# A change to a kernel

A Trainium2 kernel in raw Bass. Each change is traced through the code before it is run; then its result is given, and at the end why.

## The inputs

The reference program's inputs, by name, type and shape:

~~~text
L0_attn_x: float32 [16, 256, 128]
L0_attn_Wq: float32 [128, 128]
L0_attn_bq: float32 [128]
L0_attn_Wk: float32 [128, 128]
L0_attn_bk: float32 [128]
L0_attn_Wv: float32 [128, 128]
L0_attn_bv: float32 [128]
L0_attn_Wo: float32 [128, 128]
L0_attn_bo: float32 [128]
L0_ffn_norm1_w: float32 [128]
L0_ffn_norm2_w: float32 [128]
L0_ffn_wq: float32 [128, 128]
L0_ffn_wk: float32 [128, 128]
L0_ffn_wv: float32 [128, 128]
L0_ffn_wo: float32 [128, 128]
L0_ffn_router_w: float32 [128, 8]
L0_ffn_sh_gate: float32 [128, 256]
L0_ffn_sh_up: float32 [128, 256]
L0_ffn_sh_down: float32 [256, 128]
L0_ffn_e_gate: float32 [8, 128, 256]
L0_ffn_e_up: float32 [8, 128, 256]
L0_ffn_e_down: float32 [8, 256, 128]
L1_attn_W: float32 [400, 128]
L1_ffn_router_w: float32 [8, 128]
L1_ffn_router_b: float32 [8]
L1_ffn_experts_inter: float32 [7, 128, 512]
L1_ffn_experts_out: float32 [7, 512, 128]
~~~

## The kernel

This version passes the check below. Parts that the changes do not touch are left out, as marked.

~~~python
import functools
from collections import namedtuple
from contextlib import ExitStack
import concourse.bass as bass
from concourse import mybir
import numpy as np
F32 = mybir.dt.float32
F16 = mybir.dt.float16
BF16 = mybir.dt.bfloat16
I32 = mybir.dt.int32
U32 = mybir.dt.uint32
ALU = mybir.AluOpType
# ... lines 13 to 15 left out
P = 128
NB, S, D = 16, 256, 128
NT = NB * S
NTILE = NT // P
TC = S // P
H, DH = 16, 8
NG, NJ = 4, 4
# ... lines 23 to 26 left out
EPS_RMS = 1e-6
# ... lines 28 to 68 left out
        self.eng, self.sem, self.per, self.b, self.k = eng, sem, per, b, 0
# ... lines 70 to 74 left out
    def also(self, ins):
        self.k += 1
        ins.then_inc(self.sem, 1)
    def skip_to(self, k):
        self.k = k
        return self
# ... lines 81 to 113 left out
        elif k in (3, 9):
            lk(dve.tensor_reduce(two, sc, AX.X, ALU.max))
        elif k in (4, 10):
# ... lines 117 to 159 left out
SOFT_STEPS = 2 * NB
SOFT_BYTES = 34 * 1024
WEIGHTED_BYTES = 12 * 6 * P * 4
SHIFT_LAST = 31
# ... lines 164 to 166 left out
SOFT_AT = {"T": -43, "QK": -37, "V": -31, "PR": 46, "MXb": 2, "OTb": 29, "MXa": -8, "YT": 43, "OTa": 22}
# ... lines 168 to 171 left out
def soft_layers(nc, region, take, X, XB, cst, QK, Vx, weights, experts, split, down_w, arriving, loaded, w, cstb,
                lg, ratio, dram):
    NU, NS, NPT = H // 2, H, 8
    NPART, LIFT_FROM = 2 * (NE + 1), 4
    STEPS = range(-3, SOFT_STEPS)
    with ExitStack() as ctx:
# ... lines 178 to 181 left out
        def sem(name):
            return take(f"{name}S")
# ... lines 184 to 188 left out
        mv = sb("mv", [P, TC, 2], F32)
        ve = sb("ve", [P, 3, TC], F32)
        rs = sb("rs", [P, 3, TC], F32)
# ... lines 192 to 207 left out
        nm = sb("nm", [8, 2, S], F16)
        full = {n: sem(f"full_{n}") for n in BANK_A + BANK_B}
# ... lines 210 to 215 stand in the diff
        s_max = sem("s_max")
        s_sh = [sem(f"s_sh{a}") for a in range(2)]
# ... lines 218 to 232 left out
        def held_before(name, t):
            ring = BANK_B if name in BANK_B else BANK_A
            place = 24 * t + SOFT_AT[name]
# ... lines 236 to 242 left out
        def rows_of(tile, b):
            return [tile[:, b * TC + c, :] for c in range(TC)]
        def reach(eng, sem, count):
            if count > 0:
                eng.wait_ge(sem, count)
# ... lines 248 to 252 left out
        def sync(sp, guests):
            def shift(t, a):
                reach(sp, free["MXb" if a else "MXa"], t + 1)
                sp.dma_start(QK[SHIFT_LAST:P:32, t % 3, 2 * a:2 * a + 2, 0, :], nm[:, a, :]).then_inc(s_sh[a], 16)
            def spread(t, groups):
                reach(sp, free["QK"], t + 1)
                reach(sp, s_st, NS * (t - 2))
                for g in groups:
                    reach(sp, s_qk[g], 48 * t)
                    for c, (q, k) in enumerate(SPREAD):
                        sp.dma_start(QK[c:P:4, t % 3, g, :, :],
                                     HL[32 * g:32 * g + 32, t % 3, q:k + 1:k - q, :]).then_inc(s_qk[g], 16)
# ... lines 265 to 285 left out
        def gpsimd(pool, guests):
# ... lines 287 to 289 left out
            def normalized(t):
                kind, b = t // NB, t % NB
                pool.wait_ge(s_ln, 5 * t + 5)
                used = slice(0, 1 + 2 * kind)
                pool.tensor_tensor(rs[:, used, :], ve[:, used, :], half[:, used, :], ALU.pow).then_inc(s_y, 1)
                pool.wait_ge(s_y, 2 * t + 1)
# ... lines 296 to 308 stand in the diff
                pool.tensor_tensor(halves[1], whole, halves[0], ALU.subtract).then_inc(s_late, 1)
# ... lines 310 to 368 left out
            def high(t):
                reach(act, full["QK"], t + 1)
                ps = bank("QK").rearrange("p (a s) -> p a s", a=2)
                if t == 0:
                    act.wait_ge(loaded.s_bias, 80)
                if t < NB:
                    for k, name in enumerate(("bq", "bk")):
                        last = act.activation(HL[:, t % 3, 2 * k, :], ps[:, k, :], ACT.Identity,
                                              bias=weights[0][name][:, 0:1])
                else:
                    last = act.activation(HL[:, t % 3, 0:3:2, :], ps, ACT.Copy)
                last.then_inc(s_hi, 1)
# ... lines 381 to 444 left out
        def take_out(dve, t):
            kind, b = t // NB, t % NB
            dve.wait_ge(full["PR"], t + 1)
            ps = spaced("PR", t)
            if kind == 0:
                reach(dve, s_post, 3 * b)
# ... lines 451 to 457 stand in the diff
                for c in range(TC):
                    n = b * TC + c
                    last = dve.scalar_tensor_tensor(lg[:, n, :], lg[:, n, :], ratio[:, n:n + 1], ps[:, c, D:D + NE],
                                                    ALU.mult, ALU.add)
                last.then_inc(free["PR"], 1)
# ... lines 463 to 468 left out
        def vector(dve, guests):
            def moments(t):
                kind, b = t // NB, t % NB
# ... lines 472 to 476 left out
                for c in range(TC):
                    dve.bn_stats(stats[:, c, :], rows_of(X, b)[c]).then_inc(s_ln, 1)
                for c in range(TC):
                    dve.wait_ge(s_ln, 5 * t + c + 1)
                    dve.bn_aggr(mv[:, c, :], stats[:, c, :]).then_inc(s_ln, 1)
# ... lines 482 to 498 left out
            def post_moments(b):
                dve.wait_ge(free["PR"], b + 1)
# ... lines 501 to 689 left out
def power_layer(nc, low, weighted_in, top, take, X, cst, cstb, QK, Vx, w, Y, chosen, router, bias, yd, wi, wo, gated, dram):
    NU, NE, NA, NW, WD, WU = H // 2, 4, 4, 12, 4 * P, 6 * P
    EXPERTS, EARLY, END = 7, (NB - 3) * TC, NB - 1
    STEPS, AGAIN, EARLY_CS = range(NB + 5), 2, 2
    UNITS = gated.UNITS
# ... lines 695 to 700 left out
        def sem(name):
            return take(f"{name}P")
# ... lines 703 to 708 left out
        ve = sb("ve", [P, TC], F32)
# ... lines 710 to 712 left out
        mv = sb("mv", [P, TC, 2], F32)
        rs = sb("rs", [P, TC], F32)
# ... lines 715 to 744 left out
        free = {n: sem(f"free_{n}") for n in POWER_A + POWER_B}
# ... lines 746 to 748 left out
        s_y = sem("s_y")
# ... lines 750 to 806 left out
        def reach(eng, sem, count):
            if count > 0:
                eng.wait_ge(sem, count)
# ... lines 810 to 829 left out
        def spread(sp, t):
            reach(sp, free["QK"], t + 1)
            reach(sp, s_S, NU * (t - 2))
            if t == 0:
                sp.wait_ge(s_zero, 9)
            for g in range(NG):
                reach(sp, s_qk[g], 48 * t)
                for c, (q, k) in enumerate(SPREAD):
                    sp.dma_start(QK[c:P:4, t % 3, g, :, :],
                                 HL[32 * g:32 * g + 32, t % 3, q:k + 1:k - q, :]).then_inc(s_qk[g], 16)
        def spread_decays(sp, t):
            reach(sp, s_decay, NU * (t - 1))
            reach(sp, s_m, 96 * t)
            for k, (done, count) in enumerate(((s_part, t + 1), (s_rest, 2 * t + 1), (s_rest, 2 * t + 2))):
                sp.wait_ge(done, count)
                for role in range(2):
                    sp.dma_start(M[3 * role + k:P:32, t % 2, :, role, :], parts[:, k, :]).then_inc(s_m, 16)
# ... lines 847 to 931 left out
        def high(act, t):
            reach(act, full["QK"], t + 1)
            act.activation(HL[:, t % 3, 0:3:2, :], bank("QK").rearrange("p (a s) -> p a s", a=2), ACT.Copy)\
               .then_inc(s_hi, 1)
# ... lines 936 to 986 left out
            def out_root(t):
                act.wait_ge(s_lp, 4 * t + 4)
                reach(act, s_tmp, 2 * t)
                act.activation(lv[:, 1, :], pmv[:, :, 1], ACT.Ln, bias=eps[:, 1:2]).then_inc(s_prs, 1)
                act.wait_ge(s_prs, 2 * t + 1)
                act.activation(prs[:], lv[:, 1, :], ACT.Exp, scale=-0.5).then_inc(s_prs, 1)
# ... lines 993 to 1078 left out
            dve.tensor_tensor(HL[:, t % 3, 1:4:2, :], bank("QK").rearrange("p (a s) -> p a s", a=2),
                              HL[:, t % 3, 0:3:2, :], ALU.subtract).then_inc(free["QK"], 1)
# ... lines 1081 to 1083 left out
            dve.tensor_tensor(rest[:], bank("CS", t)[0:H, 0:S], parts[:, 0, :], ALU.subtract).then_inc(free["CS"], 1)
# ... lines 1085 to 1107 left out
                dve.scalar_tensor_tensor(lg[:], x, 0.0, ge[:], ALU.min, ALU.subtract).then_inc(free["V"], 1)
# ... lines 1109 to 1421 left out
        def sem(name):
            return take(name)
        names = ["wq0", "wk0", "wv0", "wo0", "wq2", "wk2", "wv2"]
        rows = region("rows", [P, len(names), D], F32)
        gates = region("gates", [H + NE, D], F32)
# ... lines 1427 to 1439 left out
        def sync(sp):
            for k, src in enumerate([dram["L0_attn_Wq"], dram["L0_attn_Wk"], dram["L0_attn_Wv"], dram["L0_attn_Wo"]]):
                sp.dma_start(rows[:, k, :], src).then_inc(s_rows, 16)
            xt = dram["L0_attn_x"].rearrange("b (c p) d -> p (b c) d", p=P)
            for k, (at, to) in enumerate(zip(arriving.CHUNKS, arriving.CHUNKS[1:])):
                sp.dma_start(X[:, at:to, :], xt[:, at:to, :]).then_inc(arriving.s_x[k], 16)
                if k == 0:
                    sp.dma_start(rows[:, 4:7, :], dram["L1_attn_W"][0:3 * D, :].rearrange("(a p) d -> p a d", a=3))\
                        .then_inc(s_rows, 16)
            for k, name in enumerate(["L0_ffn_wq", "L0_ffn_wk", "L0_ffn_wv"]):
                sp.dma_start(arriving.flat[:, k, :], dram[name]).then_inc(arriving.s_flat, 16)
            sp.dma_start(weights[1]["wo"][:, 0:D], dram["L0_ffn_wo"]).then_inc(arriving.s_flat, 16)
            sp.dma_start(arriving.route0[:], dram["L0_ffn_router_w"]).then_inc(arriving.s_flat, 16)
            sp.dma_start(w["norm2"][:], dram["L0_ffn_norm2_w"].rearrange("(d a) -> d a", a=1)).then_inc(arriving.s_flat, 16)
            sp.dma_start(arriving.norm[:, 0:1], dram["L0_ffn_norm1_w"].rearrange("(d a) -> d a", a=1))\
                .then_inc(arriving.s_flat, 16)
        def scalar(act):
            act.dma_start(cst[:], dram["constants"]).then_inc(s_rows, 16)
            act.dma_start(gates[0:H, :], dram["L1_attn_W"][3 * D:3 * D + H, :]).then_inc(s_rows, 16)
            act.dma_start(gates[H:H + NE, :], dram["L1_ffn_router_w"]).then_inc(s_rows, 16)
            for dst, name in ((weights[0]["bq"], "L0_attn_bq"), (weights[0]["bk"], "L0_attn_bk"), (bias_v, "L0_attn_bv")):
                act.dma_start(dst[:], dram[name].rearrange("(d a) -> d a", a=1)).then_inc(s_bias, 16)
            act.dma_start(bias_o[:], dram["L0_attn_bo"].rearrange("(a d) -> a d", a=1)).then_inc(s_bias, 16)
            act.dma_start(bias_r[:], dram["L1_ffn_router_b"].rearrange("(a e) -> a e", a=1)).then_inc(s_bias, 16)
            act.wait_ge(s_zero, 2)
            for k in range(3):
                act.dma_start(QK[SHIFT_LAST:P:32, k, :, 1, :], ones[:]).then_inc(s_one, 16)
# ... lines 1467 to 1472 left out
        def tensor(pe):
            pe.wait_ge(s_rows, 128)
            for k in range(len(names)):
                pe.transpose(turned[:, k, 0:P], rows[:, k, :], cst[:, 0:P]).then_inc(s_turned, 1)
            pe.transpose(turned[:, 7, 0:H + NE], gates[:], cst[0:H + NE, 0:H + NE]).then_inc(s_turned, 1)
# ... lines 1478 to 1484 left out
        def vector(dve):
            for k, name in enumerate(("wq", "wk", "wv", "wo")):
                dve.wait_ge(s_turned, k + 1)
                dve.tensor_copy(weights[0][name][:], turned[:, k, 0:P]).then_inc(s_set, 1)
            dve.wait_ge(s_turned, 8)
            dve.tensor_copy(weights[2]["wv"][:, 0:D], turned[:, 6, 0:P]).then_inc(s_set, 1)
            dve.wait_ge(s_bias, 80)
            dve.tensor_scalar(spread_v[:], cst[:, C_TRI + P:C_TRI + 2 * P], bias_v[:, 0:1], None, ALU.mult)\
               .then_inc(s_set, 1)
            dve.tensor_copy(weights[2]["wv"][:, D:D + H].rearrange("p (j a k) -> p a j k", j=NJ, a=2),
                            turned[:, 7, 0:H].rearrange("p (a j k) -> p a j k", j=NJ, a=2))
            dve.tensor_copy(w["router1"][:], turned[:, 7, H:H + NE]).then_inc(s_set, 1)
            for k, name in ((4, "wq"), (5, "wk")):
                for a in range(2):
                    dst = weights[2][name][:, 64 * a:64 * a + 64].rearrange("p (k j d) -> p j k d", k=2, j=NJ)
                    src = turned[:, k, 64 * a:64 * a + 64].rearrange("p (j k d) -> p j k d", k=2, j=NJ)
                    dve.tensor_copy(dst[:, 1:NJ, :, :], src[:, 0:NJ - 1, :, :])
                    last = dve.tensor_copy(dst[:, 0, :, :], src[:, NJ - 1, :, :])
                last.then_inc(s_set, 1)
            dve.wait_ge(s_turned, 9)
            dve.tensor_copy(weights[0]["bo"][:], turned[:, 0, 0:D]).then_inc(s_set, 1)
            dve.wait_ge(s_turned, 10)
            dve.tensor_copy(w["bias1"][:], turned[:, 1, 0:NE]).then_inc(s_set, 1)
# ... lines 1508 to 1523 left out
def route(nc, region, cst, chosen, idx_in, idx_out, pick, noop, yd, od):
    T, LATE, BY_ACT, TAIL = NTILE, slice(NTILE - 3 * TC, NTILE), 17, 8
    QUADS = (T - TAIL) // 4
    with ExitStack() as ctx:
# ... lines 1528 to 1530 left out
        def sem(name):
            return take(f"t{name}1")
# ... lines 1533 to 1556 left out
        part = sb("part", [P, 2, 2 * T], I32)
        place = sb("place", [P, 2, 2 * T])
# ... lines 1559 to 1566 left out
        ps = ctx.enter_context(nc.psum_tensor("tps", [P, 2, 512], F32))
        block = ctx.enter_context(nc.Block())
        HALF, FOURTH = T, T // 2
# ... lines 1570 to 1661 left out
        def _(pe):
            count = ps[:, 0, 0:T * NE].rearrange("p (t e) -> p t e", e=NE)
# ... lines 1664 to 1683 left out
            pe.matmul(count[:, T - TAIL:T, :], ahead[:], mask[:, T - TAIL:T, :], start=False, stop=True).then_inc(s_p, 1)
# ... lines 1685 to 1694 left out
                                 found[:, t, :, :].rearrange("p a n -> p (a n)"), start=(n == 0), stop=(n == 2 * T - 1))
            last.then_inc(s_p, 1)
# ... lines 1697 to 1703 stand in the diff
                   "UNITS SHARED SORTED TURNED EARLY s_rank ranked s_sg s_prod s_up s_down s_lo s_acc s_out s_sum stores")
def gated_layer(nc, big, small, temps, got_late, hTf, sg, prod, take, X, XB, cst, split, down_w, norm, lg, soft,
                tables, results):
    NBLK, TB, EX, FC = 8, 4, NE + 1, F0 // P
    NPART = len(MOE_PARTS)
    first_block = [sum(MOE_PARTS[:h]) for h in range(NPART + 1)]
    tiles = [range(TB * first_block[h], TB * first_block[h + 1]) for h in range(NPART)]
    groups = [groups_of(h) for h in range(NPART)]
    first_group = [sum(groups[:h]) for h in range(NPART + 1)]
# ... lines 1713 to 1719 stand in the diff
    ORDER = []
    for h, run in enumerate(MOE_RUNS):
        begun = sum(MOE_RUNS[:h])
        ORDER += [("shared", i) for i in range(begun, begun + run)]
# ... lines 1724 to 1726 left out
    at_sorted = [ORDER.index(("sorted", s)) for s in range(SORTED)]
    TURNING = [(kind, i if kind == "sorted" else i // 2) for kind, i in ORDER if kind == "sorted" or i % 2 == 0]
    TURNED = len(TURNING)
    def turn_of(n):
        kind, i = ORDER[n]
        return TURNING.index((kind, i if kind == "sorted" else i // 2))
    def turned_at(n):
        kind, i = ORDER[n]
        return turn_of(n) if kind == "sorted" or i % 2 == 0 else None
    with ExitStack() as ctx:
        def sem(name):
            return take(f"g{name}")
# ... lines 1739 to 1747 left out
        square, zero = got[:, 0, 0, :, :], got[:, 0, 1, :, :]
        idx = [at(small, f"idx{h}", [P, 2, len(tiles[h])], U32) for h in range(NPART)]
        W = at(small, "W", [P, 2, NTILE])
        ms = at(small, "ms", [P, TB])
        irs = at(small, "irs", [P, NTILE])
        half = at(small, "half", [P, TB])
# ... lines 1754 to 1759 stand in the diff
        c8 = [P, WIDEST, NE]
        pr = [at(temps, f"pr{h}", [P, len(tiles[h]), NE]) for h in range(NPART)]
# ... lines 1762 to 1775 left out
        place = at(temps, "place", [P, 2, WIDEST])
# ... lines 1777 to 1786 left out
        up_ps = ctx.enter_context(nc.psum_tensor("gup_ps", [P, 2, 512], F32))
# ... lines 1788 to 1793 stand in the diff
        s_lo = sem("s_lo")
# ... lines 1795 to 1810 left out
        s_sum = sem("s_sum")
# ... lines 1812 to 1818 stand in the diff
        def part_of_block(b):
            return max(h for h in range(NPART) if first_block[h] <= b)
        def group(s):
            h = max(h for h in range(NPART) if first_group[h] <= s)
            return h, s - first_group[h]
        def released(eng, n):
            kind, i = ORDER[n]
            eng.wait_ge(s_acc if kind == "shared" else s_out, i + 1)
        def stores(eng, h):
            for r in range(RING):
                eng.wait_ge(s_stored[r], 16 * sum(1 for s in range(first_group[h + 1]) if s % RING == r))
        def block_of(tile, b):
            return tile[:, b * TB:(b + 1) * TB, :]
        def results_of(b):
            return got[:, b % 2, :, :, :] if b < EARLY else got_late[:, b % 2, :, :, :]
        def arrival(b):
            if b < EARLY:
                return s_got[b % 2], 16 * 2 * TB * (b // 2 + 1)
# ... lines 1837 to 1851 stand in the diff
            pool.memset(zero, 0.0)
        def fixed_tables(pool):
            pool.memset(mask[:, WIDEST, :], 0.0)
            pool.tensor_copy(ones[:], cst[:, C_TRI + P:C_TRI + 2 * P])
            pool.tensor_tensor(ahead[:], cst[:, C_TRI:C_TRI + P], cst[:, C_IDENT:C_IDENT + P], ALU.subtract)
# ... lines 1857 to 1863 left out
        def scatter(pool, h, k):
            c, t = k // len(tiles[h]), k % len(tiles[h])
            if k == 0:
                pool.wait_ge(s_clear, 16 * ZERO_PIECES)
                pool.wait_ge(s_rank, RANKED * h + PLACED)
                pool.wait_ge(s_y, ROWS_OF * first_block[h + 1])
            pool.indirect_dma_start(tables[h], bass.IndirectOffsetOnAxis(ap=idx[h][:, c, t:t + 1], axis=0),
                                    y[:, tiles[h].start + t, :], None).then_inc(s_sorted[h], 16)
        def gather(pool, b, k):
            h, c, i = part_of_block(b), k // TB, k % TB
            if k == 0:
                stores(pool, h)
                reach(pool, s_sum, 2 * (b - 1))
                if b == EARLY:
                    pool.wait_ge(s_down, UNITS)
            t = (b - first_block[h]) * TB + i
            pool.indirect_dma_start(results_of(b)[:, c, i, :], None, results[h],
                                    bass.IndirectOffsetOnAxis(ap=idx[h][:, c, t:t + 1], axis=0)).then_inc(arrival(b)[0], 16)
        def out_root(pool, b):
# ... lines 1883 to 1888 stand in the diff
                scatter(pool, 1, k)
            for k in range(7):
                guests["fixed", k]()
# ... lines 1892 to 1905 stand in the diff
                gather(pool, b, k)
            else:
                out_root(pool, b)
# ... lines 1909 to 1911 left out
        def halves_of(k):
            kind, i = TURNING[k]
# ... lines 1914 to 1916 left out
        def last_reader(k):
            kind, i = TURNING[k]
# ... lines 1919 to 1921 left out
        def turn(pe, k):
            kind, i = TURNING[k]
            if k < 2:
                pe.wait_ge(soft.s_max, H * SOFT_STEPS)
            elif k == 2:
                pe.wait_ge(soft.s_os, 2 * SOFT_STEPS)
            else:
                pe.wait_ge(s_lo, k)
            if kind == "shared":
                pe.wait_ge(s_y, ROWS_OF * (i + 1))
                rows = [y[:, i * TB + c, :] for c in range(TB)]
            else:
                pe.wait_ge(s_sin[i % RING], 16 * (i // RING + 1))
                rows = [sin[:, i % RING, c, :] for c in range(TC)]
# ... lines 1936 to 1940 left out
        def count(pe, h, ready):
# ... lines 1942 to 1944 left out
            pe.wait_ge(s_route, CHOSEN * h + PICKED)
# ... lines 1946 to 1977 left out
        def down(pe, x):
# ... lines 1979 to 1983 left out
            if x == 0:
                pe.wait_ge(soft.s_down_w, 16 * EX)
# ... lines 1986 to 1996 left out
        def tensor(pe, guests):
            def hidden(n):
                kind, i = ORDER[n]
                e = expert(pe, n)
                pe.wait_ge(s_lo, max(2, turn_of(n) + 1))
                if n == 0:
                    pe.wait_ge(soft.s_late, 7 + 2 * EX)
                    pe.wait_ge(soft.s_exp, H * SOFT_STEPS)
                reach(pe, s_sg, n - 1)
                for weight, ps, full in ((gate_w, gate_ps, s_gate), (up_w, up_ps, s_up)):
                    if ps is up_ps:
                        reach(pe, s_prod, n - 1)
                    for c in range(FC):
                        for k, (lw, lh) in enumerate(PAIRS):
                            rows = halves_of(turn_of(n))[:, lh, :]
                            if kind == "shared":
                                rows = rows[:, i % 2 * SLOTS:(i % 2 + 1) * SLOTS]
# ... lines 2014 to 2017 left out
            for n in range(UNITS):
                if n < 4:
                    soft.drain_tensor(pe, n)
# ... lines 2021 to 2025 left out
                if n == COUNTING:
                    count(pe, 1, nobody)
                guests.get(n, nobody)()
        def high(act, k):
            act.wait_ge(s_turn, k + 1)
            if last_reader(k) is not None:
# ... lines 2032 to 2039 stand in the diff
            act.wait_ge(s_rank, RANKED * NPART)
            reach(act, s_odds, ODDS_OF * h)
            act.activation(th[:, 0:n, :], pr[h][:], ACT.Tanh, scale=0.5).then_inc(s_tanh, 1)
        def tanh_of_spread(act, h):
            n = len(tiles[h])
            act.wait_ge(s_odds, ODDS_OF * h + 9)
# ... lines 2046 to 2052 left out
        def norm_rows(act, b):
            act.wait_ge(s_l, LN_OF * b + 2 * TB + 2)
# ... lines 2055 to 2058 left out
        def tail_scalar(act, what, x):
            if what == "evacuate":
                evacuate(act, x)
            else:
# ... lines 2063 to 2069 stand in the diff
                reach(act, s_prod, n - NSG + 1)
                act.activation(sg[:, n % NSG, :], gate_ps[:, n % 2, :], ACT.Silu, scale=1.0 / LIFT).then_inc(s_sg, 1)
            for n in range(UNITS):
                if n < 4:
                    soft.drain_scalar(act, n)
# ... lines 2075 to 2080 stand in the diff
                    tanh_of_spread(act, SPREAD_AT.index(n))
                if n + 2 < UNITS and (turned_at(n + 2) or 0) >= 2:
                    high(act, turned_at(n + 2))
                guests.get(n, nobody)()
        def low(dve, k):
            dve.wait_ge(s_hi, k + 1)
            dve.scalar_tensor_tensor(halves_of(k)[:, 1, :], turned_ps(k)[:, 0:width_of(k)], norm[:, 0:1],
                                     halves_of(k)[:, 0, :], ALU.mult, ALU.subtract).then_inc(s_lo, 1)
# ... lines 2089 to 2099 left out
        def choose(dve, h, stage):
# ... lines 2101 to 2108 left out
            if stage == 0:
                lk = choosing[h] = Link(dve, s_route, CHOSEN, h)
                dve.wait_ge(soft.free["PR"], NB + 2 * first_block[h + 1])
# ... lines 2112 to 2128 left out
            else:
                lk = choosing[h]
                dve.wait_ge(s_y, ROWS_OF * first_block[h + 1] - 1)
# ... lines 2132 to 2166 left out
        def weigh(dve, h, part):
# ... lines 2168 to 2171 left out
            if part == 0:
                dve.wait_ge(s_tanh, 2 * h + 1)
# ... lines 2174 to 2184 stand in the diff
                assert lk.k == 9
            else:
                dve.wait_ge(s_tanh, 2 * h + 2)
                lk.skip_to(9)
# ... lines 2189 to 2196 left out
        def add_chosen(dve, b, c):
            if c == 0:
                dve.wait_ge(*arrival(b))
                dve.wait_ge(s_acc, 2 * b + 2)
                dve.wait_ge(s_odds, ODDS_OF * (part_of_block(b) + 1))
# ... lines 2202 to 2214 left out
        def norm_shift(dve, b):
            dve.wait_ge(s_rs, b + 1)
            dve.scalar_tensor_tensor(nm[:], mv[:, :, 0], -1.0, rs[:], ALU.mult, ALU.mult).then_inc(s_l, 1)
# ... lines 2218 to 2222 left out
        def tail_vector(dve, what, b):
# ... lines 2224 to 2227 left out
            elif what == "add1":
                add_chosen(dve, b, 1)
            elif what == "moments":
                norm_moments(dve, b)
            elif what == "shift":
# ... lines 2233 to 2240 stand in the diff
                dve.wait_ge(s_up, n + 1)
                reach(dve, s_down, n - NPROD + 1)
                dve.tensor_tensor(prod[:, n % NPROD, :], sg[:, n % NSG, :], up_ps[:, n % 2, :], ALU.mult).then_inc(s_prod, 1)
            for n in range(UNITS):
                if n < 4:
                    soft.drain_vector(dve, n)
# ... lines 2247 to 2260 left out
        def zeroed(pool, k):
            h, a, pairs = ZERO_PLAN[k]
            if k == 0:
                pool.wait_ge(soft.s_late, 7)
# ... lines 2265 to 2267 left out
        def load(sp, s):
# ... lines 2269 to 2273 left out
            rows = tables[h].rearrange("(g c p) d -> g p c d", c=TC, p=P)
            sp.dma_start(sin[:, s % RING, :, :], rows[j]).then_inc(s_sin[s % RING], 16)
        def store(sp, s):
            h, j = group(s)
            sp.wait_ge(s_out, s + 1)
            rows = results[h].rearrange("(g c p) d -> g p c d", c=TC, p=P)
            sp.dma_start(rows[j], ob[:, s % RING, :, :]).then_inc(s_stored[s % RING], 16)
        def load_place(s):
            h, j = group(s)
            earliest = 0 if h == 0 else at_sorted[first_group[h] - 1] + 3
            return max(earliest, at_sorted[s] - 5)
        def sync(sp, guests):
            for n in range(UNITS):
                for x in finished("sorted", n):
                    store(sp, ORDER[x][1])
                for s in range(SORTED):
                    if load_place(s) == n:
                        load(sp, s)
                guests.get(n, nobody)()
# ... lines 2293 to 2302 left out
def capped_mixture(nc, region, idx_in, idx_out, pick, noop, xe, Y, X, cst, cstb, wi, wo, out, yd, od):
    NX, TB, FC, AHEAD = NE - 1, CAP // P, F1 // P, 5
    NBLK = NTILE // TB
    with ExitStack() as ctx:
# ... lines 2307 to 2309 left out
        def sem(name):
            return take(f"c{name}")
# ... lines 2312 to 2316 left out
        mv = sb("mv", [P, NTILE, 2])
        rs = sb("rs", [P, NTILE])
# ... lines 2319 to 2323 left out
        ps = ctx.enter_context(nc.psum_tensor("cps", [P, 8, 512], F32))
# ... lines 2325 to 2522 left out
def build(nc, dram, out):
    with ExitStack() as ctx:
        def sb(name, shape, dt):
            return ctx.enter_context(nc.sbuf_tensor(name, shape, dt))
        X = sb("X", [P, NTILE, D], F32)
        XB = sb("XB", [P, NTILE, D], F32)
# ... lines 2529 to 2543 left out
        QK = sb("QK", [P, 3, NG, 2, S], F16)
        with ExitStack() as c1:
# ... lines 2546 to 2551 left out
            front = region.at
# ... lines 2553 to 2562 left out
            ratio = temps("ratio", [P, NTILE], F32)
            load = load_weights(nc, Region(nc, back, weighted_in.end), take, cst, arriving, X, QK, Vx, w, weights, dram)
            soft = soft_layers(nc, region, take, X, XB, cst, QK, Vx, weights, experts, split, down_w, arriving, load, w, cstb,
# ... lines 2566 to 2572 left out
            tables = [nc.dram_tensor(f"sorted{h}", [SLOTS * groups_of(h), D], F32).ap() for h in range(len(MOE_PARTS))]
            results = [nc.dram_tensor(f"mixed{h}", [SLOTS * groups_of(h), D], F32).ap() for h in range(len(MOE_PARTS))]
# ... lines 2575 to 2579 left out
            yd = nc.dram_tensor("tokens", [NT, D + 2], F32).ap()
            od = nc.dram_tensor("expert_outputs", [2 * NT + P, D], F32).ap()
            power = power_layer(nc, Region(nc, front, back), weighted_in, Region(nc, small.at, region.end), take, X,
                                cst, cstb, QK, Vx, weights[2], XB, chosen, w["router1"], w["bias1"], yd, wi, wo, gated,
                                dram)
            block = c1.enter_context(nc.Block())
            last = SOFT_STEPS - 1
            @block.sync
# ... lines 2588 to 2595 stand in the diff
            @block.gpsimd
            def _(pool):
                def guest(what, t):
                    return lambda: power.guest_gpsimd(pool, what, t)
                def head(what, b):
                    return lambda: gated.soft_gpsimd(pool, what, b)
                def several(*calls):
                    return lambda: [call() for call in calls]
                def moved(some):
                    return lambda: [gated.scatter(pool, 0, k) for k in some]
                load.gpsimd(pool)
                heads = {(-3, 0): head("nothing", 0), (1, 7): head("tables", 0)}
# ... lines 2608 to 2631 stand in the diff
            def _(act):
# ... lines 2633 to 2651 stand in the diff
                def guest(what, t):
                    return lambda: power.guest_vector(dve, what, t)
                def head(what, *stages):
                    return lambda: [gated.soft_vector(dve, what, k) for k in stages]
                def tail(*calls):
                    return lambda: [gated.tail_vector(dve, what, b) for what, b in calls]
                def several(*calls):
                    return lambda: [call() for call in calls]
                heads = {(-3, 5): lambda: load.vector(dve), (-1, 6): lambda: load.route_vector(dve, 0),
                         (0, 0): lambda: load.route_vector(dve, 1), (last, 2): head("low", 0, 1)}
                heads.update({(COUNTED - 1, 1): head("choose", 0), (COUNTED - 1, 3): head("choose", 1),
                              (COUNTED - 1, 5): head("choose", 2), (COUNTED, 1): head("rank", 0),
# ... lines 2664 to 2684 stand in the diff
            @block.tensor
            def _(pe):
                def guest(name, t):
                    return lambda: power.guest_tensor(pe, name, t)
                def head(what, *turns):
                    return lambda: [gated.soft_tensor(pe, what, k) for k in turns]
                load.tensor(pe)
                soft.tensor(pe, {(-2, 1): lambda: load.bias_tensor(pe), (-1, 5): lambda: load.route_tensor(pe, 0, soft.s_late),
# ... lines 2693 to 2700 stand in the diff
        idx_in = region("idx_in", [P, NSLOT], U32)
        idx_out = region("idx_out", [P, NSLOT], U32)
# ... lines 2703 to 2723 left out
~~~

## The check

Each version is built for the chip and then run in the instruction-level simulator with its race detector on. The run must end, and the outputs must be finite and agree with the reference within bounds. A version can fail by a data race, a semaphore race, a deadlock, NaN or inf, wrong values, a read of memory that it has not written, or a refusal by the build. The simulator fills memory that was never written with NaN and refuses most reads of bytes that still belong to an earlier tile. The race detector takes semaphore waits and drains, with what follows from them, as order. Queue order serves between TensorE's matmuls and transposes, except in the row-tile case below; on another engine it does not order a compute instruction's write after an earlier compute instruction's read, whatever the distance. It also counts as data races, when nothing orders them, two engines on one PSUM bank and 32-partition quadrant, reads included; two matmuls from different row tiles of one tiling mode into one bank and quadrant; and two Pool instructions in which different Q7 cores both read or both write the same 16 partitions, the cores being counted from each operand's start partition. A wait on an engine's compute instruction covers its earlier compute instructions. Most reads of SBUF or PSUM bytes last written under another tensor's name are refused, padding included.

## Change 1, to the kernel above

~~~diff
--- before.py
+++ after.py
@@ -210,6 +210,7 @@
         free = {n: sem(f"free_{n}") for n in BANK_A + BANK_B}
         s_ln = sem("s_ln")
         s_y = sem("s_y")
+        s_xb = sem("s_xb")
         s_hi = sem("s_hi")
         s_qk = [sem(f"s_qk{g}") for g in range(NG)]
         s_S = sem("s_S")
@@ -296,13 +297,15 @@
                 reach(pool, full["T"], t)
                 if kind == 1:
                     pool.tensor_tensor(ratio[:, b * TC:b * TC + TC], rs[:, 0, :], rs[:, 2, :], ALU.mult)
-                    for c in range(TC):
-                        pool.tensor_scalar(rows_of(XB, b)[c], rows_of(X, b)[c], mv[:, c, 0:1], rs[:, 0, c:c + 1],
-                                           ALU.subtract, ALU.mult)
                 for c in range(TC):
                     last = pool.tensor_scalar(y[:, c, :], rows_of(X, b)[c], mv[:, c, 0:1], rs[:, kind, c:c + 1],
                                               ALU.subtract, ALU.mult)
                 last.then_inc(s_y, 1)
+                if kind == 1:
+                    pool.wait_ge(s_y, 2 * t + 2)
+                    pool.tensor_tensor(XB[:, b * TC:b * TC + TC, :], y[:],
+                                       ratio[:, b * TC:b * TC + TC].unsqueeze(2).to_broadcast([P, TC, D]), ALU.mult)\
+                        .then_inc(s_xb, 1)
             def split_low(t):
                 whole, halves = part_of(t)
                 pool.wait_ge(s_high, 2 * (t - LIFT_FROM) + 2)
@@ -451,7 +454,7 @@
                 dve.tensor_tensor(ob[:], ps, weights[0]["bo"][:].unsqueeze(1).to_broadcast([P, TC, D]), ALU.add)\
                    .then_inc(free["PR"], 1)
             else:
-                dve.wait_ge(s_y, 2 * t + 2)
+                dve.wait_ge(s_xb, b + 1)
                 xt = XB[:, b * TC:b * TC + TC, :]
                 dve.tensor_tensor(xt, xt, ps[:, :, 0:D], ALU.add)
                 reach(dve, free["V"], t + 1)
@@ -1697,7 +1700,7 @@
 CAP = NT // NE
 NSLOT = CAP * (NE - 1) // P
 MOE_PARTS = (4, 4)
-MOE_RUNS = (4, 6, 6)
+MOE_RUNS = (4, 2, 10)
 SLOTS = 256
 Gated = namedtuple("Gated", "sync gpsimd scalar vector tensor soft_gpsimd soft_scalar soft_vector soft_tensor "
                    "tail_sync tail_gpsimd tail_scalar tail_vector tail_tensor zeroed scatter "
@@ -1713,7 +1716,7 @@
     WIDEST, MOST = max(len(t) for t in tiles), max(groups)
     SHARED, SORTED = NB, sum(groups)
     UNITS = SHARED + SORTED
-    EARLY = first_block[1] + 1
+    EARLY = first_block[1] + 2
     PAIRS = ((0, 0), (0, 1), (1, 0))
     NSG, NPROD, RING, FRONT_RING = 3, 4, 4, 4
     MS_BY = 1.0 / D
@@ -1754,6 +1757,7 @@
         stats = at(small, "stats", [P, TB, 6])
         mv = at(small, "mv", [P, TB, 2])
         ve = at(small, "ve", [P, TB])
+        squared = ve
         rs = at(small, "rs", [P, TB])
         tmp = at(small, "tmp", [P, TB, D])
         nm = at(small, "nm", [P, TB])
@@ -1788,6 +1792,7 @@
         turn_ps = ctx.enter_context(nc.psum_tensor("gturn_ps", [P, 512], F32))
         down_ps = ctx.enter_context(nc.psum_tensor("gdown_ps", [P, 2, 512], F32))
         s_clear = sem("s_clear")
+        s_square = sem("s_square")
         s_y = sem("s_y")
         s_turn = sem("s_turn")
         s_hi = sem("s_hi")
@@ -1812,7 +1817,7 @@
         s_l = sem("s_l")
         s_rs = sem("s_rs")
         s_tmp = sem("s_tmp")
-        RANKED, PLACED, ODDS_OF, CHOSEN, LN_OF, ROWS_OF = 14, 13, 11, 13, 2 * TB + 3, 11
+        RANKED, PLACED, ODDS_OF, CHOSEN, LN_OF, ROWS_OF = 14, 13, 11, 13, 2 * TB + 3, 3
         def reach(eng, sem, count):
             if count > 0:
                 eng.wait_ge(sem, count)
@@ -1837,15 +1842,11 @@
             return s_got[2 + b % 2], 16 * 2 * TB * ((b - EARLY - (b - EARLY) % 2) // 2 + 1)
         def scaled_rows(pool, b):
             lk = Link(pool, s_y, ROWS_OF, b)
-            pool.wait_ge(soft.free["PR"], NB + 2 * b + 2)
-            lk(pool.tensor_tensor(square, block_of(XB, b), block_of(XB, b), ALU.mult))
-            for width in (64, 32, 16, 8, 4, 2, 1):
-                lk(pool.tensor_tensor(square[:, :, 0:width], square[:, :, 0:width], square[:, :, width:2 * width], ALU.add))
-            lk(pool.tensor_scalar(ms[:], square[:, :, 0], MS_BY, EPS_RMS, ALU.mult, ALU.add))
+            pool.wait_ge(s_square, b + 1)
+            lk(pool.tensor_scalar(ms[:], squared[:], MS_BY, EPS_RMS, ALU.mult, ALU.add))
             lk(pool.tensor_tensor(irs[:, b * TB:(b + 1) * TB], ms[:], half[:], ALU.pow))
-            for c in range(b * TB, b * TB + TB):
-                last = pool.tensor_scalar(y[:, c, :], XB[:, c, :], irs[:, c:c + 1], None, ALU.mult)
-            lk.also(last)
+            lk.also(pool.tensor_tensor(block_of(y, b), block_of(XB, b),
+                                       irs[:, b * TB:(b + 1) * TB].unsqueeze(2).to_broadcast([P, TB, D]), ALU.mult))
             assert lk.k == ROWS_OF
         def nothing_rows(pool):
             pool.memset(half[:], -0.5)
@@ -1883,6 +1884,7 @@
             pool.wait_ge(s_l, LN_OF * b + 2 * TB + 1)
             reach(pool, s_tmp, b)
             pool.tensor_tensor(rs[:], ve[:], half[:], ALU.pow).then_inc(s_rs, 1)
+        ROOTS = ((1, 4), (2, 6), (3, 6), (4, 6))
         def gpsimd(pool, guests):
             scaled_rows(pool, NBLK - 1)
             for k in range(2 * len(tiles[1])):
@@ -1892,14 +1894,14 @@
             for b in range(first_block[1]):
                 for k in range(2 * TB):
                     gather(pool, b, k)
-                    if k == 6 and b >= 1:
+                    if (b, k) in ROOTS:
                         out_root(pool, b - 1)
                     guests.get(("gather", b, k), nobody)()
             guests["end"]()
             for b in range(first_block[1], EARLY):
                 for k in range(2 * TB):
                     gather(pool, b, k)
-                    if k == 0:
+                    if (b, k) in ROOTS:
                         out_root(pool, b - 1)
         def tail_gpsimd(pool, what, b, k=0):
             if what == "gather":
@@ -2032,8 +2034,17 @@
                 act.wait_ge(s_up, last_reader(k) + 1)
             act.activation(halves_of(k)[:, 0, :], turned_ps(k)[:, 0:width_of(k)], ACT.Copy, scale=norm[:, 0:1])\
                .then_inc(s_hi, 1)
-        def soft_scalar(act, k):
-            high(act, k)
+        def squares(act, b):
+            act.wait_ge(soft.free["PR"], NB + 2 * b + 2)
+            reach(act, s_y, ROWS_OF * b)
+            for c in range(TB):
+                last = act.activation(square[:, c, :], XB[:, b * TB + c, :], ACT.Square, accum_out=squared[:, c:c + 1])
+            last.then_inc(s_square, 1)
+        def soft_scalar(act, what, k):
+            if what == "squares":
+                squares(act, k)
+            else:
+                high(act, k)
         def tanh_of_logits(act, h):
             n = len(tiles[h])
             act.wait_ge(s_route, CHOSEN * (h + 1))
@@ -2063,7 +2074,7 @@
                 norm_rows(act, x)
         def finished(kind, n):
             return [x for x in ({5: (0, 1), 6: (2, 3)}.get(n, (n - 3,) if n > 6 else ())) if ORDER[x][0] == kind]
-        TANH, SPREAD_AT = (10, 18), (13, 21)
+        TANH, SPREAD_AT = (11, 19), (16, 24)
         def scalar(act, guests):
             def gate(n):
                 act.wait_ge(s_gate, n + 1)
@@ -2075,6 +2086,8 @@
                 for x in finished("sorted", n):
                     evacuate(act, x)
                 gate(n)
+                if n == 3:
+                    squares(act, NBLK - 1)
                 if n in TANH:
                     tanh_of_logits(act, TANH.index(n))
                 if n in SPREAD_AT:
@@ -2174,11 +2187,13 @@
                 lk(dve.tensor_scalar(o, t, -1.0, 1.0, ALU.mult, ALU.add))
                 lk(dve.reciprocal(o, o))
                 lk(dve.tensor_scalar(o, o, 2.0, -1.0, ALU.mult, ALU.add))
+            elif part == 1:
+                lk.skip_to(3)
                 lk(dve.tensor_tensor(s, o, sel[h][:, 1, :, :], ALU.mult))
                 lk(dve.tensor_reduce(all_, o, AX.X, ALU.add))
-            elif part == 1:
-                lk.skip_to(5)
                 lk(dve.tensor_reduce(one_, s, AX.X, ALU.add))
+            elif part == 2:
+                lk.skip_to(6)
                 lk(dve.tensor_scalar(one_, one_, -1.0, 1.0, ALU.mult, ALU.add))
                 lk(dve.reciprocal(all_, all_))
                 lk(dve.tensor_tensor(one_, one_, all_, ALU.mult))
@@ -2233,8 +2248,8 @@
                 norm_shift(dve, b)
             else:
                 norm_added(dve, b)
-        CHOOSING, RANKING = (4, 4, 5, 8), (8, 8, 9, 9)
-        WEIGHING = {11: (0, 0), 12: (0, 1), 14: (0, 2), 19: (1, 0), 20: (1, 1), 22: (1, 2)}
+        CHOOSING, RANKING = (4, 5, 6, 10), (8, 8, 9, 10)
+        WEIGHING = {13: (0, 0), 14: (0, 1), 15: (0, 2), 18: (0, 3), 21: (1, 0), 22: (1, 1), 23: (1, 2), 26: (1, 3)}
         def vector(dve, guests):
             def product(n):
                 dve.wait_ge(s_sg, n + 1)
@@ -2588,8 +2603,8 @@
             def _(sp):
                 load.sync(sp)
                 soft.sync(sp, {})
-                gated.sync(sp, {51: lambda: power.spread(sp, 0), 56: lambda: power.spread(sp, 1),
-                                60: lambda: power.spread_decays(sp, 0), 61: lambda: power.spread_decays(sp, 1)})
+                gated.sync(sp, {48: lambda: power.spread(sp, 0), 54: lambda: power.spread(sp, 1),
+                                58: lambda: power.spread_decays(sp, 0), 60: lambda: power.spread_decays(sp, 1)})
                 power.sync(sp)
             COUNTED = NB + 2 * MOE_PARTS[0] + 2
             LATE = range(gated.EARLY, 8)
@@ -2608,24 +2623,24 @@
                 for k in range(ZERO_PIECES):
                     heads[2 + k // 2, 2 + k % 2 * 2] = functools.partial(gated.zeroed, pool, k)
                 for b in range(7):
-                    heads[19 + 2 * b, 1] = head("rows", b)
-                places = [(t, u) for t in range(COUNTED, SOFT_STEPS) for u in range(8) if (t, u) >= (COUNTED, 6)]
-                count = 2 * 4 * MOE_PARTS[0]
-                for k, place in enumerate(places):
-                    some = range(k, k + 1) if count <= len(places) else \
-                        range(k * count // len(places), (k + 1) * count // len(places))
-                    if some.start < count:
-                        heads[place] = several(moved(some), heads.get(place, nobody))
+                    heads[19 + 2 * b, 3] = head("rows", b)
+                count, c = 2 * 4 * MOE_PARTS[0], COUNTED
+                places = [(c, 6), (c, 7), (c + 1, 0), (c + 1, 1), (c + 1, 2), (c + 1, 6), (c + 1, 7)]
+                places += [(c + 2, u) for u in range(4)]
+                places += [(t, u) for t in range(c + 2, SOFT_STEPS) for u in range(8) if (t, u) >= (c + 2, 6)]
+                for k in range(count):
+                    heads[places[k]] = several(moved((k,)), heads.get(places[k], nobody))
                 soft.gpsimd(pool, heads)
                 gated.gpsimd(pool, {**{("fixed", k): guest("fixed", k) for k in range(7)},
-                                    ("gather", 2, 3): several(guest("root", 0), guest("norm0", 0), guest("norm1", 0)),
-                                    ("gather", 3, 1): guest("root", 1),
-                                    ("gather", 3, 3): several(guest("norm0", 1), guest("norm1", 1)),
+                                    ("gather", 2, 2): several(guest("root", 0), guest("norm0", 0), guest("norm1", 0)),
+                                    ("gather", 2, 7): guest("root", 1),
+                                    ("gather", 3, 1): several(guest("norm0", 1), guest("norm1", 1)),
                                     "end": several(guest("root", 2), guest("norm0", 2), guest("norm1", 2))})
-                tail = {(1, 2): functools.partial(gated.tail_gpsimd, pool, "root", gated.EARLY - 1)}
+                tail = {(0, 4): functools.partial(gated.tail_gpsimd, pool, "root", 4),
+                        (1, 4): functools.partial(gated.tail_gpsimd, pool, "root", 5)}
                 for n, (b, k) in enumerate((b, k) for b in LATE for k in range(8)):
-                    tail[n // 3, (1, 4, 7)[n % 3]] = functools.partial(gated.tail_gpsimd, pool, "gather", b, k)
-                for b, t in zip(LATE, (3, 6, 9)):
+                    tail[n // 2, (2, 6)[n % 2]] = functools.partial(gated.tail_gpsimd, pool, "gather", b, k)
+                for b, t in zip(LATE, (4, 8)):
                     tail[t, 5] = functools.partial(gated.tail_gpsimd, pool, "root", b)
                 power.gpsimd(pool, tail)
             @block.scalar
@@ -2633,19 +2648,23 @@
                 def guest(what, t):
                     return lambda: power.guest_scalar(act, what, t)
                 def front(*turns):
-                    return lambda: [gated.soft_scalar(act, k) for k in turns]
+                    return lambda: [gated.soft_scalar(act, "turn", k) for k in turns]
+                def squares(b):
+                    return lambda: gated.soft_scalar(act, "squares", b)
                 def rows(b):
                     return lambda: gated.tail_scalar(act, "rows", b)
                 def several(*calls):
                     return lambda: [call() for call in calls]
                 load.scalar(act)
-                soft.scalar(act, {(last, 1): front(0, 1)})
-                gated.scalar(act, {41: rows(0), 46: rows(1), 52: rows(2), 47: guest("T", 0), 49: guest("QK", 0),
-                                   51: guest("V", 0), 53: guest("T", 1), 55: guest("QK", 1),
-                                   57: several(guest("V", 1), guest("softplus", 0)), 58: rows(3), 59: guest("CS", 0),
-                                   61: guest("CS", 1)})
-                after = {(0, 0): guest("factors", 0), (1, 4): rows(gated.EARLY - 1)}
-                after.update({(t, 7): rows(b) for b, t in zip(LATE, (3, 6, 9))})
+                heads = {(19 + 2 * b, 1): squares(b) for b in range(7)}
+                heads[last, 1] = several(front(0, 1), heads[last, 1])
+                soft.scalar(act, heads)
+                gated.scalar(act, {39: rows(0), 45: rows(1), 49: rows(2), 44: guest("T", 0), 46: guest("QK", 0),
+                                   48: guest("V", 0), 50: guest("T", 1), 52: guest("QK", 1),
+                                   54: several(guest("V", 1), guest("softplus", 0)), 56: guest("CS", 0),
+                                   59: guest("CS", 1), 60: rows(3)})
+                after = {(0, 0): guest("factors", 0), (1, 0): rows(4), (1, 7): rows(5)}
+                after.update({(t, 7): rows(b) for b, t in zip(LATE, (4, 8))})
                 power.scalar(act, after)
             @block.vector
             def _(dve):
@@ -2664,21 +2683,21 @@
                               (COUNTED, 2): head("rank", 1), (COUNTED, 4): head("rank", 2),
                               (COUNTED, 5): several(head("rank", 3), head("choose", 3))})
                 soft.vector(dve, heads)
-                gated.vector(dve, {37: tail(("add0", 0)), 38: tail(("add1", 0), ("moments", 0)), 40: tail(("shift", 0)),
-                                   41: several(tail(("added", 0)), guest("moments", 0)), 42: tail(("add0", 1)),
-                                   43: tail(("add1", 1), ("moments", 1)), 44: guest("moments", 1), 45: tail(("shift", 1)),
-                                   46: tail(("added", 1)), 47: guest("moments", 2),
-                                   48: tail(("add0", 2)), 49: guest("QK", 0), 50: tail(("add1", 2), ("moments", 2)),
-                                   52: tail(("shift", 2)), 53: tail(("added", 2), ("add0", 3)),
-                                   54: tail(("add1", 3), ("moments", 3)), 55: guest("QK", 1), 57: tail(("shift", 3)),
-                                   58: guest("gates", 0), 59: tail(("added", 3)),
-                                   60: several(guest("rows", 0), guest("gates", 1)),
-                                   61: several(tail(("shared", gated.UNITS - 3)), guest("rows", 1))})
-                after = {(0, 0): tail(("shared", gated.UNITS - 2)), (0, 2): tail(("shared", gated.UNITS - 1))}
-                b = gated.EARLY - 1
-                after.update({(0, 5): tail(("add0", b)), (0, 7): tail(("add1", b)), (1, 0): tail(("moments", b)),
-                              (1, 3): tail(("shift", b)), (1, 5): tail(("added", b))})
-                for b, t in zip(LATE, (3, 6, 9)):
+                gated.vector(dve, {36: tail(("add0", 0)), 37: tail(("add1", 0), ("moments", 0)), 39: tail(("shift", 0)),
+                                   40: several(tail(("added", 0)), guest("moments", 0)), 41: tail(("add0", 1)),
+                                   42: tail(("add1", 1), ("moments", 1)), 43: guest("moments", 1), 44: tail(("shift", 1)),
+                                   45: tail(("added", 1)), 46: several(guest("QK", 0), guest("moments", 2)),
+                                   47: tail(("add0", 2)), 48: tail(("add1", 2), ("moments", 2)), 49: tail(("shift", 2)),
+                                   50: tail(("added", 2)), 52: guest("QK", 1), 55: guest("gates", 0),
+                                   56: tail(("add0", 3)), 57: several(guest("rows", 0), guest("gates", 1)),
+                                   58: tail(("add1", 3), ("moments", 3)), 59: guest("rows", 1), 60: tail(("shift", 3)),
+                                   61: tail(("shared", gated.UNITS - 3), ("add0", 4))})
+                after = {(0, 0): tail(("shared", gated.UNITS - 2)),
+                         (0, 1): tail(("add1", 4)), (0, 2): tail(("shared", gated.UNITS - 1)),
+                         (0, 3): tail(("moments", 4)), (0, 5): tail(("add0", 5), ("added", 3)),
+                         (0, 7): tail(("add1", 5), ("shift", 4)), (1, 1): tail(("added", 4)),
+                         (1, 2): tail(("moments", 5)), (1, 6): tail(("shift", 5)), (2, 1): tail(("added", 5))}
+                for b, t in zip(LATE, (4, 8)):
                     after.update({(t, 0): tail(("add0", b)), (t, 2): tail(("add1", b)), (t, 4): tail(("moments", b)),
                                   (t, 6): tail(("shift", b)), (t + 1, 0): tail(("added", b))})
                 power.vector(dve, after)
@@ -2693,8 +2712,8 @@
                                  (-1, 7): lambda: load.route_tensor(pe, 1, soft.s_late),
                                  (COUNTED, 0): head("count", COUNTED - 1), ("T", COUNTED + 2): head("counted", 0),
                                  (last, 0): head("turn", 0, 1)})
-                gated.tensor(pe, {46: guest("T", 0), 48: guest("QK", 0), 50: guest("V", 0), 52: guest("T", 1),
-                                  54: guest("QK", 1), 56: guest("V", 1), 59: guest("CS", 0), 61: guest("CS", 1)})
+                gated.tensor(pe, {43: guest("T", 0), 45: guest("QK", 0), 47: guest("V", 0), 49: guest("T", 1),
+                                  51: guest("QK", 1), 53: guest("V", 1), 56: guest("CS", 0), 58: guest("CS", 1)})
                 power.tensor(pe, {(-1, 7): lambda: gated.tail_tensor(pe, gated.UNITS - 2),
                                   (0, 1): lambda: gated.tail_tensor(pe, gated.UNITS - 1)})
         region = Region(nc, front, back + WEIGHTED_BYTES)
~~~

### Trace

1. The hunks, in order.
- New semaphore `s_xb` in `soft_layers`.
- `normalized`: `XB` rows are now `y * ratio`, after a wait on `s_y`, raising `s_xb`.
- `take_out` waits on `s_xb` instead of `s_y`.
- `MOE_RUNS` becomes (4, 2, 10); `EARLY` goes from 5 to 6.
- `squared = ve`: an alias of the gated `ve`.
- New semaphore `s_square`; `ROWS_OF` goes from 11 to 3.
- `scaled_rows` loses the Pool square-and-add tree and the wait on `soft.free["PR"]`; it reads `squared`.
- `ROOTS` moves the `out_root` calls.
- New `squares` on ScalarE writes `square` and `squared`.
- `TANH`, `SPREAD_AT`, `CHOOSING`, `RANKING`, `WEIGHING` move; `weigh` gets four parts; `squares(act, 7)` comes at n == 3.
- The guest tables of all five engines move.

2. `normalized`, kind 1, t = 16, b = 0. Pool raises `s_y` to 33 with the pow, waits 33, writes `ratio`, writes `y`, and raises 34. The new `wait_ge(s_y, 2 * t + 2)` is 34. It names a later Pool instruction than the `ratio` write, so it covers both inputs of the new product. At t = 31 the wait is 64, matched by two increments per step.

3. Is the new Pool read of `y` ordered before the next write of `y`? The `s_xb` instruction of step t reads `y[:]`. At t + 1 Pool issues the pow, then `pool.wait_ge(s_y, 2 * t + 1)` waits on that pow, a later Pool instruction, before `y` is written. That wait covers the read. TensorE only reads `y`.

4. `take_out`: `s_xb` reaches b + 1 after the XB write of block b, values 1 to 16. That instruction follows the wait on `s_y` at 2t + 2, so the dropped wait is implied. For the value, y·ratio = (X − mv)·rs1·rs0·rs2 must equal (X − mv)·rs0, which needs rs1·rs2 = 1. The lines that fill `ve` and `half` are left out. The use of `ratio` to rescale `lg` is consistent with ratio = rs0/rs1.

5. `squares` and `scaled_rows`. ScalarE waits `free["PR"]` at NB + 2b + 2 (18 for b = 0, 32 for b = 7), the wait Pool lost. Pool inherits it through `s_square` at b + 1. Does `squares(b)` overwrite `squared` while Pool reads it? `reach(act, s_y, 3 * b)` waits for the third link of block b − 1, which covers the read in its first link. The count is two `lk` calls and one `also`, equal to 3. The last of four activations raises `s_square` and covers the other three. The write of `ms` in block b follows the read of `ms` in block b − 1 by the chain s_y → ScalarE → `s_square`. The four `square[:, c, :]` outputs are disjoint, and across blocks the same chain orders them.

6. The alias `squared = ve`. The bytes keep one name. The next writer is VectorE in `norm_moments(0)`, after `add_chosen` waits on `s_odds` at 11 for part 0. That depends on `tanh_of_logits(0)`, at ScalarE n = 11, after `squares(7)` at n = 3. The Pool read in `scaled_rows(7)` precedes every gather, and the gather data is awaited through `arrival(0)`. `stores(pool, 0)` and the scatters' wait on `s_y` at 24 stand before gather 0 on Pool, so the read has completed before the DMA is issued.

7. `square` is `got[:, 0, 0]`, overwritten by gather 0. Pool has waited `s_square` at 8 in `scaled_rows(7)` before that gather. First writer of these bytes is now ScalarE at soft step 19; earlier users of the region are left out.

8. `ORDER`: 62 units, SHARED 16, SORTED 46. With 23 groups per part (the definition is left out): shared 0–3 at n = 0–3, sorted 0–22 at 4–26, shared 4–5 at 27–28, sorted 23–45 at 29–51, shared 6–15 at 52–61. `load_place(23)` = max(29, 24) = 29. Is the load too late? SP issues it at its own n = 29 after storing unit 26 at the latest; TensorE waits `s_sin` for unit 29. The turn for unit 29 comes early on TensorE and ScalarE (`high` at n = 27). The store at SP n = 29 is unit 26 and needs `evacuate(26)` at ScalarE n = 29, after `high(turn of 29)` at n = 27, which needs the turn, which needs load 23.

9. Follow that chain. SP at n = 29 runs `finished("sorted", 29)` = (26,), sorted 22, so `store` waits `s_out` at 23 before the loads. `evacuate(act, 26)` stands at ScalarE n = 29. At ScalarE n = 27, `turned_at(29)` is a sorted turn, so `high` waits `s_turn` for it. TensorE's `turn` waits `s_sin[23 % 4]` at 96, raised only by load 23. Load 23 sits behind store 22 on SP. The cycle: load 23 ← store 22 ← evacuate(26) at n = 29 ← high at n = 27 ← turn ← load 23.

10. Test against the passing schedule. With runs (4, 6, 6): shared 4–9 at 27–32, sorted 23 at 33, `load_place` = max(29, 28) = 29, `high` at n = 31, after evacuate at 29. No cycle, and the "+3" in `earliest` matches the position of that last store, which supports this layout.

11. Does another reading of `MOE_RUNS` remove the cycle? The lines appending sorted units are left out. With three runs and two parts, each run followed by part h while h < 2 is the reading above. The comparison of guests supports an earlier part 1 end: with old runs, sorted ends at 55; with new at 51. The `add0` of block 0 moves only from 37 to 36. It needs the gather after all part-0 stores, which stand at 29 in both. Yet Pool issues those gathers after `scatter(1)`, consistent with both. With EARLY 6 the gathers of block 4 need `stores(pool, 1)`: last sorted at 51, stored at 54; `add0` of 4 at VectorE n = 61 fits. The moved guests (T at 43, three to four earlier) also fit. If the groups split unevenly, g for part 0, the arithmetic is unchanged: last sorted at g + 3, first of part 1 at g + 6, load at g + 6, `high` at g + 4, evacuate at g + 6. The cycle holds for any g.

12. Remaining places. `weigh`: 3 links, `skip_to(3)`, 3 links, `skip_to(6)`, 3 links, 9 in all; part 3 takes the `else`. `ROOTS` gives roots 0–3; roots 4 and 5 at (0, 4), (1, 4); roots 6, 7 at (4, 5), (8, 5), in order. `rows(0)` at ScalarE 39 needs `shift 0` at VectorE 39, after `product(39)`, which needs only `gate(39)`. Scatter places: 7 + 4 + 2 + 24 = 37, at least 32. `RANKING` and `CHOOSING` both end at 10; their order is in lines left out.

13. Weighing. The soft-layer changes and the `squares` handshake close on printed waits. The shortened middle run puts the first load of part 1 behind a store whose evacuation follows, on ScalarE, a `high` that needs that load. That cycle holds on every schedule, given the unit order of step 8. Races in the earlier phase that depend on lines left out could come first, but none is shown. The forecast is a deadlock.

Verdict before the run: it deadlocks (chance of passing: 10 in 100).

### Result

The version deadlocked.

~~~text
DeadlockException: Deadlock detected!
simulate(): machine quiescent with 10 timeline(s) still parked — deadlock:
  Core 0: ACT waits for PE, PE waits for SP, SP waits for ACT.
  Core 0: ACT is stuck at I-5809 (EventSemaphore, just before kernel.py:2035): gs_turn (Sem159) is 26 and must be >= 27. PE I-19959 (Matmult, kernel.py:1939) would add 1, but comes 1 instruction after I-19958, where PE is stuck; 27 more instructions would add to it.
  Core 0: PE is stuck at I-19958 (Matmult, kernel.py:1939): gs_sin3 (Sem172) is 80 and must be >= 96. SP I-1077 (DMACopy, kernel.py:2290) would add 16, but comes 3 instructions after I-1072, where SP is stuck; 5 more instructions would add to it.
  Core 0: SP is stuck at I-1072 (DMACopy, kernel.py:2295): gs_out (Sem179) is 21 and must be >= 22. ACT I-5813 (Activation, kernel.py:2062) would add 1, but comes 3 instructions after I-5809, where ACT is stuck; 24 more instructions would add to it.
  Core 0: PL is stuck at I-2365 (EventSemaphore, just before kernel.py:1881): gs_stored1 (Sem181) is 80 and must be >= 96. SP I-1072 (DMACopy, kernel.py:2295) would add 16, but SP is stuck at it; 6 more instructions would add to it.
  Core 0: DVE is stuck at I-9984 (TensorScalarPtr, kernel.py:2100): gs_hi (Sem160) is 26 and must be >= 27. ACT I-5810 (Activation, kernel.py:2035) would add 1, but comes 1 instruction after I-5809
~~~

## Why change 1 failed

Another version passed the same check. Against the failing version (the hunks that bear on the fault; 5 others are left out):

~~~diff
--- before.py
+++ after.py
@@ -1700,7 +1700,7 @@
 CAP = NT // NE
 NSLOT = CAP * (NE - 1) // P
 MOE_PARTS = (4, 4)
-MOE_RUNS = (4, 2, 10)
+MOE_RUNS = (4, 4, 8)
 SLOTS = 256
 Gated = namedtuple("Gated", "sync gpsimd scalar vector tensor soft_gpsimd soft_scalar soft_vector soft_tensor "
                    "tail_sync tail_gpsimd tail_scalar tail_vector tail_tensor zeroed scatter "
@@ -2295,7 +2296,7 @@
             sp.dma_start(rows[j], ob[:, s % RING, :, :]).then_inc(s_stored[s % RING], 16)
         def load_place(s):
             h, j = group(s)
-            earliest = 0 if h == 0 else at_sorted[first_group[h] - 1] + 3
+            earliest = 0 if h == 0 else at_sorted[first_group[h] - 1] + 2
             return max(earliest, at_sorted[s] - 5)
         def sync(sp, guests):
             for n in range(UNITS):
~~~

The message names the cycle: ACT waits for PE, PE for SP, SP for ACT. With `MOE_RUNS = (4, 2, 10)` only two shared units separate the sorted parts. Call the last sorted unit of part 0 position L; the first of part 1 stands at L + 3.

`load_place` gives max(L + 3, L − 2) = L + 3, and `sync` issues stores before loads. ScalarE calls `high(act, turned_at(n + 2))` for that unit at n = L + 1, which needs the turn, which needs the load.

The numbers fit 23 groups in part 0, L = 26. PE waits `gs_sin3` ≥ 96 (load 23: 23 % 4 = 3, 16·6). ACT waits `gs_turn` ≥ 27 (turn 26) at n = 27. SP is stuck in `store` of sorted 21 at n = 28, waiting `gs_out` ≥ 22, which `evacuate(act, 25)` raises at ScalarE n = 28.

In the passing kernel the middle run of 6 put that `high` at n = 31, after both evacuations. The repair `(4, 4, 8)` puts it at n = 29, after them again; this cures the cycle. `+ 2` alone would leave the load behind store 21 (not run). The rule comes from the code, and these waits would block on a chip too: the Trainium skill, "Debugging Trainium Hangs", lists unsatisfiable semaphore waits as a cause of hangs.

The trace in hindsight. The forecast was right. Step 9 decided it. One link is imprecise: "store 22 ← evacuate(26) at n = 29" is a real dependency, but SP stops one step earlier, at store 21 (n = 28, `gs_out` 21, needing 22), behind `evacuate(act, 25)`. Step 6 stands: in `gpsimd`, `scaled_rows(pool, NBLK - 1)` and the scatters' wait on `s_y` at 24 come before the first gather. Two side remarks are false, and neither bears on the cycle. Step 11 says the guests moved "three to four earlier", but none moved by more than three. Step 12 says `product(39)` "needs only `gate(39)`", but it also waits on `s_up` and `s_down`. Steps 8 and 11 guessed the unit order and 23 groups from left-out lines; `gs_sin3` ≥ 96 and `gs_turn` ≥ 27 confirm both. Step 4 rested on left-out lines; the run deadlocked before any values were compared, and five hunks of the passing version are not shown, so it stays open.

To carry over. When the run lengths of a unit order change, recompute where each load sits on its issuing queue and check that no store ahead of it waits on an evacuation queued behind a look-ahead step that needs that load.
